# A change to a kernel

A Trainium2 kernel in Tile. Each change is traced through the code before it is run; then its result is given, and at the end why.

## The inputs

From the reference program:

~~~python
kernel_name = 'mk_perceiver_d4_seqx_r4_4fa2cb'
~~~

The reference program's inputs, by name, type and shape:

~~~text
x: float32 [2, 256, 256]
ctx_1024: float32 [2, 4096, 256]
mask_BxS2_ik0: int32 [2, 4096]
L0_xattn_q_w: float32 [256, 256]
L0_xattn_q_b: float32 [256]
L0_xattn_k_w: float32 [256, 256]
L0_xattn_k_b: float32 [256]
L0_xattn_v_w: float32 [256, 256]
L0_xattn_v_b: float32 [256]
L0_attn_w_down_q: float32 [128, 256]
L0_attn_w_down_kv: float32 [128, 256]
L0_attn_w_up_q: float32 [1024, 128]
L0_attn_w_up_k: float32 [1024, 128]
L0_attn_w_up_v: float32 [1024, 128]
L0_attn_w_out: float32 [256, 1024]
L0_attn_ln_scale: float32 [256]
L0_attn_ln_bias: float32 [256]
L0_ffn_w1: float32 [1024, 256]
L0_ffn_conv_w: float32 [1024, 1, 3]
L0_ffn_conv_b: float32 [1024]
L0_ffn_w2: float32 [256, 1024]
L1_xattn_Wq: float32 [256, 256]
L1_xattn_Wk: float32 [256, 256]
L1_xattn_Wv: float32 [256, 256]
L1_xattn_Wo: float32 [256, 256]
L1_attn_Wq: float32 [256, 256]
L1_attn_Wk: float32 [256, 256]
L1_attn_Wv: float32 [256, 256]
L1_attn_Wu: float32 [256, 256]
L1_attn_bu: float32 [256]
L1_ffn_gate_w: float32 [256, 16]
L1_ffn_gate_b: float32 [16]
L1_ffn_shared_wg: float32 [256, 128]
L1_ffn_shared_wu: float32 [256, 128]
L1_ffn_shared_wd: float32 [128, 256]
L1_ffn_experts_wg: float32 [16, 256, 128]
L1_ffn_experts_wu: float32 [16, 256, 128]
L1_ffn_experts_wd: float32 [16, 128, 256]
L2_attn_norm_w: float32 [256]
L2_attn_Wq: float32 [256, 1024]
L2_attn_Wkv: float32 [256, 2048]
L2_attn_Wout: float32 [1024, 256]
L2_attn_Wg: float32 [256, 16]
L2_ffn_W_r: float32 [256, 256]
L2_ffn_W_k: float32 [256, 256]
L2_ffn_W_v: float32 [256, 256]
L2_ffn_mu_r: float32 [256]
L2_ffn_mu_k: float32 [256]
L3_xattn_Wq: float32 [256, 256]
L3_xattn_Wk: float32 [256, 256]
L3_xattn_Wv: float32 [256, 256]
L3_xattn_Wp: float32 [256, 256]
L3_xattn_focusing_factor: float32 []
L3_attn_Wqkv: float32 [256, 768]
L3_attn_bqkv: float32 [768]
L3_attn_Wout: float32 [256, 256]
L3_attn_bout: float32 [256]
L3_ffn_wqkv: float32 [2, 256, 1536]
L3_ffn_q_scale: float32 [2, 64]
L3_ffn_k_scale: float32 [2, 64]
L3_ffn_wo: float32 [2, 512, 256]
L3_ffn_ln_g: float32 [2, 256]
L3_ffn_ln_b: float32 [2, 256]
L3_ffn_w1: float32 [2, 256, 1364]
L3_ffn_b1: float32 [2, 1364]
L3_ffn_w2: float32 [2, 682, 256]
L3_ffn_b2: float32 [2, 256]
~~~

## The kernel

This version passes the check below. Parts that the changes do not touch are left out, as marked.

~~~python
from contextlib import ExitStack, contextmanager, nullcontext
import numpy as np
import concourse.bass as bass
import concourse.tile as tile
from concourse import mybir
from concourse.masks import make_identity
F32 = mybir.dt.float32
BF16 = mybir.dt.bfloat16
I32 = mybir.dt.int32
AF = mybir.ActivationFunctionType
ALU = mybir.AluOpType
AX = mybir.AxisListType
P = 128
NB = 2
S = 256
T = NB * S
NT = T // P
D = 256
ND = D // P
NK = 4096
KC = 512
NKC = NK // KC
H = 16
DH = D // H
HP = 32
NC16 = H * HP // P
NHALF = NC16 // 2
VH = DH + 1
VW = (H - 1) * VH + HP
NG = P // HP
HID = 682
NHC = -(-HID // P)
NEG = -1e30
KEY_OFF = -1e9
MAGIC = 12582912.0
KEEP = 11
# ... lines 37 to 47 stand in the diff
    def banks(self, mm=2, sc=2, acc=2):
        assert mm + 2 * sc + acc <= 8
        with self.tc.tile_pool(name="psum", space=bass.MemoryType.PSUM, reuse_waits="tile") as pool:
            before = self.psum, self.bufs
# ... lines 52 to 62 stand in the diff
        return self.bank("acc", name)
    def sm(self, *shape, dtype=F32, tag=None, name="sm"):
        n = int(np.prod(shape))
        return self.small.tile([P, *shape], dtype, tag=tag or f"sm{n}", name=name)
    def load(self, *names):
        nc = self.nc
        t = self.weights.tile([P, 2048], F32, tag="w", name=f"w_{names[0]}")
        at, parts = 0, []
        for name in names:
            src = self.ins[name]
            n = int(np.prod(src.shape[1:]))
            letters = "abcde"[: len(src.shape) - 1]
            flat = src
            view = t[:, at : at + n]
            if len(letters) > 1:
                flat = src.rearrange(f"p {' '.join(letters)} -> p ({' '.join(letters)})")
                sizes = {c: s for c, s in zip(letters, src.shape[1:])}
                view = view.rearrange(f"p ({' '.join(letters)}) -> p {' '.join(letters)}", **sizes)
            nc.sync.dma_start(out=t[:, at : at + n], in_=flat)
            parts.append(view)
            at += n
        assert at <= 2048, (names, at)
        return parts[0] if len(parts) == 1 else parts
    def vec(self, name, pool=None):
        src = self.ins[name]
        t = (pool or self.const).tile(list(src.shape), F32, name=f"c_{name}", tag=f"c_{name}")
        self.nc.sync.dma_start(out=t, in_=src)
        return t
    def constants(self):
        nc, const = self.nc, self.const
# ... lines 93 to 98 left out
        nc.gpsimd.memset(self.mean_of, 1.0 / D)
        self.eps5 = c([P, 1], "eps5")
        nc.gpsimd.memset(self.eps5, 1e-5)
    def matmuls(self, out, pairs):
        for i, (lhsT, rhs) in enumerate(pairs):
            self.nc.tensor.matmul(out, lhsT=lhsT, rhs=rhs, start=i == 0, stop=i == len(pairs) - 1)
    def copy(self, out, in_):
        self.nc.any.tensor_copy(out, in_)
    def layernorm(self, chunks, name, gamma=None, beta=None, center=True, eps=None):
        nc = self.nc
# ... lines 109 to 127 stand in the diff
                continue
            nc.vector.scalar_tensor_tensor(
                out[:, d, :], chunks[d], gamma[:, d : d + 1], rstd, ALU.mult, ALU.mult
            )
            if beta is not None:
                nc.vector.tensor_scalar_add(out[:, d, :], out[:, d, :], beta[:, d : d + 1])
        return out
    def norm(self, x, name="h"):
        return self.layernorm([x[:, d, :] for d in range(ND)], name)
    def new_x(self, pool=None):
        return (pool or self.stream).tile([P, ND, T], F32, tag="x", name="x", bufs=2)
    def project(self, w, chunks, m):
        ps = self.mm("proj")
        self.matmuls(ps, [(w[:, d, m * P : (m + 1) * P], c) for d, c in enumerate(chunks)])
        return ps
    def add_projection(self, x, w, chunks, bias=None, more=(), pool=None):
        nc = self.nc
        new = self.new_x(pool)
        for m in range(ND):
            ps = self.project(w, chunks, m)
            if bias is None:
                nc.vector.tensor_tensor(new[:, m, :], x[:, m, :], ps, ALU.add)
            else:
                nc.vector.scalar_tensor_tensor(
                    new[:, m, :], ps, bias[:, m : m + 1], x[:, m, :], ALU.add, ALU.add
                )
            for y in more:
                nc.vector.tensor_tensor(new[:, m, :], new[:, m, :], y[:, m, :], ALU.add)
        return new
    def self_attention(self, work, qT, kT, v_of, oT, head_rows, scale, mask=None, causal=False, gates=None):
        nc = self.nc
        per = P // head_rows
        for b in range(NB):
            for c in range(qT.shape[1]):
                o = self.acc("o")
                for i0 in range(0, per, 2):
                    pT = work.tile([P, 2, 2, S], F32, tag="pT", name="pT", bufs=3)
                    for qt in range(2):
# ... lines 166 to 182 left out
                        top = self.sm(2, name="top")
# ... lines 184 to 188 left out
                        for j in range(2):
                            nc.scalar.activation(
# ... lines 191 to 193 left out
                                bias=top[:, j : j + 1],
                                scale=scale,
                                accum_out=r[:, j : j + 1],
# ... lines 197 to 219 left out
                self.copy(oT[:, c, b * S : (b + 1) * S], o[:, :S])
    def values16(self, work, wv, chunks, bias=None):
        nc = self.nc
        v = work.tile([P, NT, H, HP], F32, tag="v16", name="v16", bufs=1)
        nc.gpsimd.memset(v, 0.0)
        for t in range(NT):
            ps = self.mm("v_ps")
            self.matmuls(ps[:, :D], [(c[:, t * P : (t + 1) * P], wv[:, d, :]) for d, c in enumerate(chunks)])
            view = ps[:, :D].rearrange("p (h e) -> p h e", e=DH)
            if bias is None:
                self.copy(v[:, t, :, :DH], view)
# ... lines 231 to 262 stand in the diff
                        nc.vector.tensor_scalar_add(a.qT[:, c, :], ps, q_bias[:, c : c + 1])
                        continue
                    for b in range(NB):
                        at = slice(b * S, (b + 1) * S)
# ... lines 267 to 282 stand in the diff
        NR = NB * NKC
        self.den_row = c([P, P], "den_row")
        for g in range(NG):
            at = g * HP + DH
            nc.vector.tensor_copy(
                self.den_row[:, g * HP : (g + 1) * HP], self.ident[:, at : at + 1].to_broadcast([P, HP])
            )
        self.key_masks = self.tc.dram_tile([2, NR, KC], F32, name="key_masks")
        with self.banks(), self.tc.tile_pool(name="mask", bufs=1) as tmp:
            mi = tmp.tile([NR, KC], I32, name="mask_i", tag="mask_i")
            nc.sync.dma_start(out=mi, in_=self.ins["mask"])
            mf = tmp.tile([NR, KC], F32, name="mask_f", tag="mask_f")
            nc.vector.tensor_copy(mf, mi)
            masks = tmp.tile([NR, 2, KC], F32, name="masks", tag="masks")
            nc.vector.tensor_scalar(masks[:, 0, :], mf, 0.0, KEY_OFF, ALU.is_gt, ALU.mult)
# ... lines 298 to 303 left out
            for b in range(NB):
                for sign, base in ((1, -b * NKC), (-1, b * NKC + NKC - 1)):
                    nc.gpsimd.affine_select(
                        out=rows[:, b, :],
                        in_=rows[:, b, :],
                        pattern=[[0, P]],
                        compare_op=ALU.is_ge,
                        fill=0.0,
                        base=base,
                        channel_multiplier=sign,
# ... lines 314 to 328 left out
    def quantize_tokens(self, work, out, src, rows):
        nc = self.nc
        scale, inverse = self.sm(rows, name="scale"), self.sm(rows, name="inverse")
        nc.vector.tensor_reduce(scale, src, AX.X, ALU.max, apply_absolute_value=True)
# ... lines 333 to 338 left out
    def quantize_weights(self, work, w, n):
        nc = self.nc
        total = self.sm(1, name="w_abs")
        nc.vector.tensor_reduce(total, w, AX.X, ALU.add, apply_absolute_value=True)
        ps = self.mm("w_mean")
        nc.tensor.matmul(ps[:, :1], lhsT=self.ones, rhs=total, start=True, stop=True)
        inverse, scale = self.sm(1, name="w_inv"), self.sm(1, name="w_scale")
# ... lines 346 to 348 left out
        for at in range(0, 2048, 1024):
            part = w[:, at : at + 1024]
            self.quantize(work, part, part, scale, inverse, -1.0, 1.0)
    def to_tokens(self, out, src):
        for t2 in range(0, NT, 2):
            ps = self.mm("tok_ps")
            for t in range(2):
                for d in range(ND):
                    at = (t2 + t) * P
                    self.nc.tensor.transpose(
                        ps[:, (t * ND + d) * P : (t * ND + d + 1) * P], src[:, d, at : at + P], self.ident
                    )
            self.copy(out[:, t2 : t2 + 2, :], ps.rearrange("p (t f) -> p t f", t=2))
    def from_tokens(self, outs, src, n):
        for m in range(0, n, 4):
            k = min(4, n - m)
            ps = self.mm("feat_ps")
            for i in range(k):
                self.nc.tensor.transpose(ps[:, i * P : (i + 1) * P], src[:, (m + i) * P : (m + i + 1) * P], self.ident)
            self.copy(outs(m, k), ps[:, : k * P].rearrange("p (k t) -> p k t", k=k))
# ... lines 369 to 379 stand in the diff
        nc.sync.dma_start(out=ctx, in_=net.ins["ctxT"][b, kc])
        k = self.key_tiles[((2 * b + half) * NKC + kc) % len(self.key_tiles)]
        self.keys[b, half, kc] = k
        rows = k.rearrange("(g r) c n -> g r c n", r=HP)
# ... lines 384 to 390 stand in the diff
            if d == ND - 1:
                if self.k_bias is None:
                    nc.scalar.copy(dense, ps)
                else:
                    nc.scalar.activation(dense, ps, AF.Identity, bias=self.k_bias[:, half : half + 1])
                for i in range(H // 2):
                    g = i % NG * HP
                    nc.sync.dma_start(out=k[g : g + DH, i // NG, :], in_=dense[i * DH : (i + 1) * DH, :])
            yield
        if half:
            return
        v = self.vpool.tile([P, KC // P, VW], F32, name="xv", tag="xv")
        nc.gpsimd.memset(v, 1.0)
# ... lines 404 to 417 stand in the diff
            q0 = b * S + qt * P
            for ci in range(NHALF):
                c = half * NHALF + ci
                for i0 in range(0, NG, 2):
                    sc = self.net.sc("s1")
                    for j in range(2):
                        rows = slice((i0 + j) * HP, (i0 + j + 1) * HP)
                        nc.tensor.matmul(
                            sc[:, j, :], lhsT=self.qT[rows, c, q0 : q0 + P], rhs=k[rows, ci, :], start=True, stop=True
                        )
# ... lines 428 to 433 stand in the diff
        for qt in range(2):
            top = self.tops[qt]
            nc.vector.tensor_reduce(
                top.rearrange("p (h e) -> p h e", e=HP)[:, :, DH], mx[:, qt], AX.X, ALU.max, negate=True
            )
            tp = self.net.mm("top_ps")
            for ci in range(NHALF):
                nc.tensor.transpose(tp[:, ci * P : (ci + 1) * P], top[:, ci * P : (ci + 1) * P], self.net.ident)
# ... lines 442 to 448 stand in the diff
        def scores(ci, t2):
            c = half * NHALF + ci
            pairs = [net.sc("s2") for _ in range(2)]
            for kk in range(2):
                kt = 2 * t2 + kk
                k = self.keys[b, half, kt // (KC // P)]
                at = slice(kt % (KC // P) * P, (kt % (KC // P) + 1) * P)
                for i in range(NG):
                    rows = slice(i * HP, (i + 1) * HP)
                    nc.tensor.matmul(
                        pairs[i // 2][:, i % 2, kk * S : (kk + 1) * S],
                        lhsT=k[rows, ci, at],
                        rhs=self.qT[rows, c, b * S : (b + 1) * S],
                        start=True,
                        stop=True,
                    )
            weights[ci, t2] = []
            for sc in pairs:
                p = self.ppool.tile([P, 2, 2 * S], F32, name="p", tag="p")
                nc.scalar.activation(p, sc, AF.Exp, scale=DH**-0.5)
                weights[ci, t2].append(p)
# ... lines 470 to 475 stand in the diff
                v = self.values[b, kt // (KC // P)]
                for i in range(NG):
                    at = ((half * NHALF + ci) * NG + i) * VH
                    nc.tensor.matmul(
                        self.acc[i * HP : (i + 1) * HP, :S],
                        lhsT=v[:, kt % (KC // P), at : at + HP],
                        rhs=ps[i // 2][:, i % 2, kk * S : (kk + 1) * S],
                        start=kt == 0,
                        stop=kt == NK // P - 1,
# ... lines 485 to 496 stand in the diff
        a = self.ppool.tile([P, S], F32, name="a", tag="a", bufs=2)
# ... lines 498 to 504 stand in the diff
        if self.v_bias is not None:
            nc.vector.tensor_scalar_add(out, out, self.v_bias[:, c : c + 1])
def l0_xattn(net, x):
# ... lines 508 to 516 stand in the diff
    wuq, wuqs = net.load("L0a_wuq", "L0a_wuqs")
    wuk, wuks = net.load("L0a_wuk", "L0a_wuks")
    wout = net.load("L0a_wout")
    g, be = net.vec("L0a_g"), net.vec("L0a_b")
    h0 = net.norm(x)
    h = net.layernorm([h0[:, d, :] for d in range(ND)], "h2", gamma=g, beta=be)
    hc = [h[:, d, :] for d in range(ND)]
    NCH = 8
    with tc.tile_pool(name="l0a", bufs=1) as big, tc.tile_pool(name="l0a_w", bufs=2) as work:
        cos, sin = net.vec("rope_cos", big), net.vec("rope_sin", big)
        lat = []
        for i, w in enumerate((wdq, wdkv)):
            t = big.tile([P, T], F32, name=f"lat{i}", tag=f"lat{i}")
            net.copy(t, net.project(w, hc, 0))
# ... lines 531 to 556 left out
def l0_ffn(net, x):
# ... lines 558 to 560 left out
    NCH = 8
    with tc.tile_pool(name="l0f", bufs=1) as big, tc.tile_pool(name="l0f_w", bufs=2) as work:
# ... lines 563 to 583 left out
        for t in range(NT):
# ... lines 585 to 587 left out
                    sc[:, m // 4, (m % 4) * P : (m % 4 + 1) * P], hid[:, m, t * P : (t + 1) * P], net.ident
                )
            tok = work.tile([P, 1, 1024], F32, tag="tok", name="tok")
            net.copy(tok[:, 0, :], sc.rearrange("p a b -> p (a b)"))
            net.quantize_tokens(work, tok, tok, 1)
            net.from_tokens(lambda m, k: hidq[:, m : m + k, t * P : (t + 1) * P], tok[:, 0, :], NCH)
        return net.add_projection(x, w2, [hidq[:, c, :] for c in range(NCH)])
def l1_xattn(net, x):
# ... lines 596 to 604 stand in the diff
    with tc.tile_pool(name="sa", bufs=1) as big, tc.tile_pool(name="sa_w", bufs=2) as work:
        qk = []
        for n, (w, bias) in enumerate(((wq, qb), (wk, kb))):
            t = big.tile([P, NC16, T], F32, name=f"qk{n}", tag=f"qk{n}")
            for c in range(NC16):
                ps = net.project(w, hc, c)
                if bias is None:
                    net.copy(t[:, c, :], ps)
                else:
                    nc.vector.tensor_scalar_add(t[:, c, :], ps, bias[:, c : c + 1])
            qk.append(t)
        v = net.values16(work, wv, hc, vb)
        oT = big.tile([P, NC16, T], F32, name="oT", tag="oT")
        net.self_attention(work, qk[0], qk[1], lambda t, hd: v[:, t, hd, :], oT, HP, scale, mask=mask)
        return net.add_projection(x, wo, [oT[:, c, :] for c in range(NC16)], bias=ob)
def l1_attn(net, x):
    wq, wk = net.load("L1a_wq", "L1a_wk")
    wv, wo = net.load("L1a_wv", "L1a_wo")
    ob = net.vec("L1a_ob")
    return small_attention(net, x, net.norm(x), wq, wk, wv, wo, 1.0 / 16.0, ob=ob)
def l1_ffn(net, x):
    nc, tc, const = net.nc, net.tc, net.const
    E = 16
# ... lines 628 to 630 left out
    nc.gpsimd.iota(number, pattern=[[1, E]], base=0, channel_multiplier=0, allow_small_or_imprecise_dtypes=True)
    h = net.norm(x)
    hc = [h[:, d, :] for d in range(ND)]
    with tc.tile_pool(name="l1f", bufs=1) as big, tc.tile_pool(name="l1f_w", bufs=2) as work:
# ... lines 635 to 638 left out
        ps = net.mm("gate_ps")
# ... lines 640 to 648 left out
        weight, tops = tile3("weight"), []
        for n in range(2):
            top, first = big.tile([P, NT], F32, name=f"top{n}", tag=f"top{n}"), net.sm(NT, name="first")
# ... lines 652 to 664 left out
        total = net.sm(NT, name="total")
        nc.vector.tensor_tensor(total, tops[0][0], tops[1][0], ALU.add)
        nc.vector.reciprocal(total, total)
        for top, one in tops:
# ... lines 669 to 672 left out
        ps = net.mm("wT_ps")
# ... lines 674 to 678 left out
        accs = [net.acc("moe_acc") for _ in range(ND)]
# ... lines 680 to 706 left out
def l2_xattn(net, x):
# ... lines 708 to 710 left out
    with (
        tc.tile_pool(name="l2x", bufs=1) as big,
        tc.tile_pool(name="l2x_t", bufs=NKC + 2) as cpool,
        tc.tile_pool(name="l2x_n", bufs=3) as npool,
# ... lines 715 to 719 left out
                t = cpool.tile([P, ND, KC], F32, name="ctxT", tag="ctxT")
# ... lines 721 to 769 left out
def l2_attn(net, x):
    nc, tc, const = net.nc, net.tc, net.const
    wq, wk = net.load("L2a_wq"), net.load("L2a_wk")
    wv, wout = net.load("L2a_wv"), net.load("L2a_wout")
    wg = net.vec("L2a_wg")
    nw = net.vec("L2a_nw")
    eps = const.tile([P, 1], F32, name="eps_rms", tag="eps_rms")
# ... lines 777 to 779 left out
    hc = [h[:, d, :] for d in range(ND)]
    NCH = 8
    with tc.tile_pool(name="l2a", bufs=1) as big, tc.tile_pool(name="l2a_w", bufs=2) as work:
# ... lines 783 to 786 left out
        ps = net.mm("gate_ps")
# ... lines 788 to 825 left out
def l2_ffn(net, x):
    nc, tc = net.nc, net.tc
    wr, wk, wv = net.load("L2f_wr", "L2f_wk", "L2f_wv")
# ... lines 829 to 835 left out
    with tc.tile_pool(name="l2f", bufs=1) as big:
        mixed = [big.tile([P, ND, T], F32, name=f"mix{i}", tag=f"mix{i}") for i in range(2)]
        for m in range(ND):
            prev = shifted(net, big, h, m, f"prev{m}")
            for i in range(2):
                t = big.tile([P, T], F32, name="part", tag="part", bufs=2)
                nc.vector.tensor_scalar_mul(t, prev, rest[i][:, m : m + 1])
                nc.vector.scalar_tensor_tensor(
                    mixed[i][:, m, :], h[:, m, :], mu[i][:, m : m + 1], t, ALU.mult, ALU.add
# ... lines 845 to 847 left out
        for m in range(ND):
            ps = net.project(wr, [mixed[0][:, d, :] for d in range(ND)], m)
            nc.scalar.activation(r[:, m, :], ps, AF.Sigmoid)
            ps = net.project(wk, [mixed[1][:, d, :] for d in range(ND)], m)
            nc.scalar.activation(k[:, m, :], ps, AF.Relu)
            nc.vector.tensor_tensor(k[:, m, :], k[:, m, :], k[:, m, :], ALU.mult)
        new = net.new_x()
        for m in range(ND):
            ps = net.project(wv, [k[:, d, :] for d in range(ND)], m)
            nc.vector.tensor_tensor(r[:, m, :], r[:, m, :], ps, ALU.mult)
# ... lines 858 to 879 stand in the diff
        for sign, base in ((1, 0), (-1, DH - 1)):
            nc.gpsimd.affine_select(
                out=sb,
                in_=sb,
                pattern=[[-sign * DH, P // DH], [0, DH]],
                compare_op=ALU.is_ge,
                fill=0.0,
# ... lines 887 to 974 stand in the diff
                den = net.mm("lin_den")
                net.matmuls(den[:, :S], [(km, qT[:, m, at])])
                r = work.tile([P, S], F32, tag="rden", name="rden")
                nc.vector.tensor_scalar_add(r, den[:, :S], 1e-6)
                nc.vector.reciprocal(r, r)
                nc.vector.tensor_tensor(yT[:, m, at], ps[:, :S], r, ALU.mult)
        return net.add_projection(x, wp, [yT[:, d, :] for d in range(ND)])
def keep_if(nc, ap, sign, base, n):
    nc.gpsimd.affine_select(
        out=ap, in_=ap, pattern=[[-sign, n]], compare_op=ALU.is_ge, fill=NEG, base=base, channel_multiplier=sign
    )
def causal_mask(nc, mask, window=None):
    for qt in range(2):
        keep_if(nc, mask[:, qt, :], 1, qt * P, S)
        if window is not None:
            keep_if(nc, mask[:, qt, :], -1, window - qt * P, S)
def l3_attn(net, x):
    nc = net.nc
    wq, wk = net.load("L3a_wq", "L3a_wk")
    wv, wo = net.load("L3a_wv", "L3a_wo")
    qb, kb, vb, ob = (net.vec(f"L3a_{n}b") for n in "qkvo")
    mask = net.const.tile([P, 2, S], F32, name="band", tag="band")
    nc.gpsimd.memset(mask, 0.0)
    for qt in range(2):
# ... lines 999 to 1003 left out
def l3_ffn(net, x):
    nc, tc = net.nc, net.tc
    NH, DHL, NCH = 8, 64, 4
    y = net.norm(x)
    with tc.tile_pool(name="l3f", bufs=1) as big, tc.tile_pool(name="l3f_w", bufs=2) as work:
# ... lines 1009 to 1012 left out
        for layer in range(2):
            n = lambda name: f"L3f{layer}_{name}"
            wq, wk = net.load(n("wq"), n("wk"))
            wv, wo = net.load(n("wv"), n("wo"))
# ... lines 1017 to 1019 left out
            hc = [y[:, 0, :], shifted(net, work, y, 1, "shift_a")]
# ... lines 1021 to 1037 left out
            hc = [h[:, d, :] for d in range(ND)]
# ... lines 1039 to 1067 left out
def rotated(net, work, out, t, ps, scale, table):
    nc = net.nc
    NH, E = 8, 64
    heads = lambda ap: ap.rearrange("p (h e) -> p h e", e=E)
    wide = lambda ap: ap.unsqueeze(1).to_broadcast([P, NH, ap.shape[-1]])
    sq = work.tile([P, NH * E], F32, tag="sq", name="sq")
# ... lines 1074 to 1083 left out
    half = E // 2
    cos, sin = table[:, t % 2, 0, :], table[:, t % 2, 1, :]
    for to, of in ((slice(0, half), slice(half, E)), (slice(half, E), slice(0, half))):
# ... lines 1087 to 1090 left out
BLOCKS = [
# ... lines 1092 to 1094 left out
    l1_xattn,
# ... lines 1096 to 1099 left out
    l2_ffn,
    l3_xattn,
    l3_attn,
    l3_ffn,
]
def perceiver(tc, ins, out):
    with ExitStack() as ctx:
        net = Net(tc, ctx, ins, out)
# ... lines 1108 to 1120 stand in the diff
def head_rows(w):
    out = np.zeros((*w.shape[:-1], H, HP), w.dtype)
    out[..., :DH] = w.reshape(*w.shape[:-1], H, DH)
    return out.reshape(*w.shape[:-1], H * HP)
def per_partition(v):
    return v.reshape(-1, P).T
def head_bias(v, row, value):
    out = np.zeros((H, HP), np.float32)
    if v is not None:
        out[:, :DH] = v.reshape(H, DH)
# ... lines 1131 to 1144 left out
def xpos_tables():
    half = np.arange(0, 64, 2, dtype=np.float32)
# ... lines 1147 to 1150 left out
    base = (half + np.float32(0.4 * 64)) / np.float32(1.4 * 64)
    power = (t - S // 2) / np.float32(64)
    scale = base[None, :] ** power[:, None]
    scale = np.concatenate([scale, scale], -1)
# ... lines 1155 to 1158 left out
def layouts(i):
    a = {}
    a["xT"] = by_rows(i["x"].reshape(T, D).T)
    ctx = i["ctx_1024"]
# ... lines 1163 to 1205 left out
    wq, wk, wv = np.split(i["L3_attn_Wqkv"], 3, -1)
# ... lines 1207 to 1233 left out
    ins = {
        name: nc.dram_tensor(f"in_{name}", a.shape, mybir.dt.from_np(a.dtype), kind="ExternalInput").ap()
        for name, a in arrays.items()
    }
# ... lines 1238 to 1242 left out
~~~

## The check

Each version is built for the chip and then run in the instruction-level simulator with its race detector on. The run must end, and the outputs must be finite and agree with the reference within bounds. A version can fail by a data race, a semaphore race, a deadlock, NaN or inf, wrong values, a read of memory that it has not written, or a refusal by the build. The simulator fills memory that was never written with NaN and refuses most reads of bytes that still belong to an earlier tile. Tile gives a tile its slot at its first write; tiles of one tag take their slots in the order in which the code first writes them, while other ready work may be reordered; a deadlock over slots is found when the kernel is built. The race detector takes semaphore waits and drains, with what follows from them, as order. Queue order serves between TensorE's matmuls and transposes, except in the row-tile case below; on another engine it does not order a compute instruction's write after an earlier compute instruction's read, whatever the distance. It also counts as data races, when nothing orders them, two engines on one PSUM bank and 32-partition quadrant, reads included; two matmuls from different row tiles of one tiling mode into one bank and quadrant; and two Pool instructions in which different Q7 cores both read or both write the same 16 partitions, the cores being counted from each operand's start partition. A wait on an engine's compute instruction covers its earlier compute instructions. Most reads of SBUF or PSUM bytes last written under another tensor's name are refused, padding included.

## Change 1, to the kernel above

~~~diff
--- before.py
+++ after.py
@@ -37,11 +37,12 @@
 class Net:
     def __init__(self, tc, ctx, ins, out):
         self.tc, self.nc, self.ins, self.out = tc, tc.nc, ins, out
-        self.psum, self.bufs = None, {}
+        self.psum, self.temp, self.bufs = None, None, {}
+        self.turn, self.acc_in_use = False, False
         pool = lambda name, **k: ctx.enter_context(tc.tile_pool(name=name, **k))
         self.const = pool("const", bufs=1)
         self.stream = pool("stream", bufs=2)
-        self.weights = pool("weights", bufs=4)
+        self.weights = pool("weights", bufs=3)
         self.small = pool("small", bufs=6)
         self.constants()
     @contextmanager
@@ -52,11 +53,18 @@
             self.psum, self.bufs = pool, dict(mm=mm, sc=sc, acc=acc)
             yield
             self.psum, self.bufs = before
+    @contextmanager
+    def stage(self):
+        with self.banks(), self.tc.tile_pool(name="temp", bufs=2, reuse_waits="tile") as self.temp:
+            yield
     def bank(self, tag, name):
         shape = [P, 2, 512] if tag == "sc" else [P, 512]
         return self.psum.tile(shape, F32, tag=tag, name=name, bufs=self.bufs[tag])
     def mm(self, name="mm"):
-        return self.bank("mm" if self.bufs["mm"] else "acc", name)
+        return self.bank("mm", name)
+    def spare(self, name):
+        self.turn = not self.turn and not self.acc_in_use
+        return self.bank("acc" if self.turn else "mm", name)
     def sc(self, name="sc"):
         return self.bank("sc", name)
     def acc(self, name="acc"):
@@ -109,19 +117,19 @@
         if center:
             mean = self.mm("mean")
             self.matmuls(mean, [(self.mean_of, x) for x in chunks])
-            xc = self.stream.tile([P, ND, T], F32, tag="xc", name="xc", bufs=1)
+            xc = self.temp.tile([P, ND, T], F32, tag="xc", name="xc", bufs=1)
             for d in range(ND):
                 nc.vector.tensor_tensor(xc[:, d, :], chunks[d], mean, ALU.subtract)
             chunks = [xc[:, d, :] for d in range(ND)]
-        sq = self.stream.tile([P, ND, T], F32, tag="sq", name="sq", bufs=1)
+        sq = self.temp.tile([P, ND, T], F32, tag="sq", name="sq", bufs=1)
         for d in range(ND):
             nc.scalar.activation(sq[:, d, :], chunks[d], AF.Square)
         var = self.mm("var")
         self.matmuls(var, [(self.mean_of, sq[:, d, :]) for d in range(ND)])
-        rstd = self.stream.tile([P, T], F32, tag="rstd", name="rstd")
+        rstd = self.temp.tile([P, T], F32, tag="rstd", name="rstd")
         nc.scalar.activation(rstd, var, AF.Sqrt, bias=self.eps5 if eps is None else eps)
         nc.vector.reciprocal(rstd, rstd)
-        out = self.stream.tile([P, ND, T], F32, tag=name, name=name, bufs=1)
+        out = self.temp.tile([P, ND, T], F32, tag=name, name=name, bufs=1)
         for d in range(ND):
             if gamma is None:
                 nc.vector.tensor_tensor(out[:, d, :], chunks[d], rstd, ALU.mult)
@@ -231,32 +239,18 @@
             else:
                 nc.vector.tensor_tensor(v[:, t, :, :DH], view, bias.rearrange("p (h e) -> p h e", e=DH), ALU.add)
         return v
-    def context_attention(self, x, h, q_bias, k_bias, v_bias, wq, wk, wv, wo, layer, alive=None):
+    def context_attention(self, x, q_bias, k_bias, v_bias, wq, wk, wv, wo, layer, alive=None):
         nc, tc = self.nc, self.tc
-        with (
-            self.banks(mm=0, sc=3, acc=2),
-            tc.tile_pool(name="xa", bufs=1) as big,
-            tc.tile_pool(name="xa_ctx", bufs=2) as cpool,
-            tc.tile_pool(name="xa_v", bufs=NKC + 2) as vpool,
-            tc.tile_pool(name="xa_p", bufs=4) as ppool,
-        ):
-            a = ContextAttention(self, layer, cpool, vpool, ppool)
-            a.qT = big.tile([P, NC16, T], F32, name="xa_qT", tag="qT")
-            a.aT = big.tile([P, NC16, T], F32, name="xa_aT", tag="aT")
+        with tc.tile_pool(name="xa", bufs=1) as big, tc.tile_pool(name="xa_ctx", bufs=2) as cpool:
+            a = ContextAttention(self, layer, big, cpool)
             a.wk, a.wv, a.k_bias, a.v_bias = wk, wv, k_bias, v_bias
-            for i in range(2):
-                t = big.tile([P, NHALF * P], F32, name=f"xa_top{i}", tag=f"top{i}")
-                nc.gpsimd.memset(t, 0.0)
-                a.tops.append(t)
-            for i in range(NKC + 2):
-                t = big.tile([P, NHALF, KC], F32, name=f"xa_k{i}", tag=f"k{i}")
-                nc.gpsimd.memset(t, 1.0)
-                a.key_tiles.append(t)
             units = [(b, half) for b in range(NB) for half in range(2)]
             chunks = iter([a.project_keys(*u, kc) for u in units for kc in range(NKC)])
-            with tc.manual_schedule(engines={mybir.EngineType.PE}):
-                for _ in range(2):
-                    run(next(chunks))
+            with self.stage(), tc.manual_schedule(engines={mybir.EngineType.PE}):
+                begun = [next(chunks) for _ in range(2)]
+                for chunk in begun:
+                    run(chunk, ND)
+                h = self.norm(x)
                 for c in range(NC16):
                     ps = self.project(wq, [h[:, d, :] for d in range(ND)], c)
                     if alive is None:
@@ -267,16 +261,30 @@
                         nc.vector.tensor_scalar(
                             a.qT[:, c, at], ps[:, at], q_bias[:, c : c + 1], alive[:, b : b + 1], ALU.add, ALU.mult
                         )
-                for b, half in units:
+            with (
+                self.banks(mm=1, sc=3, acc=1),
+                tc.tile_pool(name="xa_v", bufs=NKC + 1) as vpool,
+                tc.tile_pool(name="xa_p", bufs=4) as ppool,
+                tc.tile_pool(name="focus", bufs=3) as fpool,
+                tc.manual_schedule(engines={mybir.EngineType.PE}),
+            ):
+                a.vpool, a.ppool = vpool, ppool
+                for chunk in begun:
+                    run(chunk)
+                focused = self.focus.take_in(layer, fpool)
+                for (b, half), n_in in zip(units, (2, 3, 1, 2)):
                     mx = self.small.tile([P, 2, H // 2, NKC], F32, tag="mx", name="mx", bufs=2)
+                    aside = self.focus.project(n_in)
                     for kc in range(NKC):
-                        more = next(chunks, iter(())) if kc + 1 < NKC else iter(())
-                        a.first_scores(b, half, kc, mx, more)
-                    more = next(chunks, iter(()))
-                    run(more, ND)
+                        more = next(chunks, iter(())) if kc + 2 <= NKC else iter(())
+                        a.first_scores(b, half, kc, mx, more, aside, n_in)
+                    run(aside)
                     a.shift_queries(b, half, mx)
-                    a.weigh(b, half, more)
-            return self.add_projection(x, wo, [a.aT[:, c, :] for c in range(NC16)])
+                    a.weigh(b, half, chunks, focused)
+                run(focused)
+                self.focus.add_up()
+            with self.stage():
+                return self.add_projection(x, wo, [a.aT[:, c, :] for c in range(NC16)])
     def context_constants(self):
         nc, const = self.nc, self.const
         c = lambda shape, name, dtype=F32: const.tile(shape, dtype, name=name, tag=name)
@@ -369,11 +377,125 @@
 def run(steps, n=None):
     for _ in steps if n is None else zip(range(n), steps):
         pass
+FOCUS_STEPS = DH + 1
+class Focus:
+    def __init__(self, net):
+        self.net, self.nc = net, net.nc
+        const, nc = net.const, net.nc
+        src = net.ins["L3x_wkv"]
+        self.wkv = const.tile(list(src.shape), F32, name="wkv", tag="wkv")
+        nc.sync.dma_start(out=self.wkv, in_=src)
+        self.power = net.vec("L3x_ff")
+        self.eps = const.tile([P, 1], F32, name="eps6", tag="eps6")
+        nc.gpsimd.memset(self.eps, 1e-6)
+        self.rank0 = const.tile([P, DH], BF16, name="rank0", tag="rank0")
+        nc.gpsimd.iota(
+            self.rank0, pattern=[[-1, DH]], base=DH - 1, channel_multiplier=0, allow_small_or_imprecise_dtypes=True
+        )
+        self.kv = [const.tile([P, ND, P + 1], F32, name=f"kv{b}", tag=f"kv{b}") for b in range(NB)]
+    def magnitudes(self, y, total, t, ps):
+        self.nc.scalar.activation(y[:, t, :], ps, AF.Prelu, alpha=-0.01, accum_out=total[:, t : t + 1])
+    def weigh(self, y, total):
+        nc = self.nc
+        top, norm = (self.net.sm(NT, name=n) for n in ("f_top", "f_norm"))
+        nc.scalar.activation(y, y, AF.Ln, bias=self.eps)
+        nc.gpsimd.tensor_scalar(y, y, self.power[:, 0:1], 1.0, ALU.mult, ALU.mult)
+        nc.vector.tensor_reduce(top, y, AX.X, ALU.max, negate=True)
+        for t in range(NT):
+            nc.scalar.activation(
+                y[:, t, :], y[:, t, :], AF.Exp, bias=top[:, t : t + 1], accum_out=norm[:, t : t + 1]
+            )
+        factor = self.net.sm(NT, name="f_factor", tag="f_factor")
+        nc.vector.tensor_scalar(factor, total, 1.0 / D, 1e-6, ALU.mult, ALU.add)
+        nc.vector.reciprocal(norm, norm)
+        nc.vector.tensor_tensor(factor, factor, norm, ALU.mult)
+        return factor
+    def sparsify(self, pool, y, factor):
+        nc = self.nc
+        NH = NT * H
+        w = y.rearrange("p t (h e) -> p (t h) e", e=DH)
+        rank = pool.tile([P, NH, DH], BF16, tag="rank", name="rank", bufs=1)
+        nc.vector.tensor_copy(rank, self.rank0.unsqueeze(1).to_broadcast([P, NH, DH]))
+        yield
+        for s in range(1, DH):
+            n = DH - s
+            ge = pool.tile([P, NH, DH], BF16, tag="ge", name="ge", bufs=2)
+            nc.vector.tensor_tensor(ge[:, :, :n], w[:, :, :n], w[:, :, s:], ALU.is_ge)
+            nc.vector.tensor_tensor(rank[:, :, s:], rank[:, :, s:], ge[:, :, :n], ALU.add)
+            nc.vector.tensor_tensor(rank[:, :, :n], rank[:, :, :n], ge[:, :, :n], ALU.subtract)
+            yield
+        flat = y.rearrange("p t d -> p (t d)")
+        nc.vector.scalar_tensor_tensor(
+            flat, rank.rearrange("p h e -> p (h e)"), float(KEEP), flat, ALU.is_lt, ALU.mult
+        )
+        for t in range(NT):
+            nc.vector.tensor_scalar_mul(y[:, t, :], y[:, t, :], factor[:, t : t + 1])
+        yield
+    def take_in(self, b, pool):
+        self.b, self.pool, self.waiting, self.done, self.n_in = b, pool, [], None, 0
+        return self.steps(pool)
+    def steps(self, pool):
+        for kc in range(NKC):
+            y, factor, v = self.waiting.pop(0)
+            steps = self.sparsify(pool, y, factor)
+            for n, _ in enumerate(steps):
+                if n == DH // 2:
+                    self.add_up()
+                elif n == FOCUS_STEPS - 1:
+                    self.done = kc, y, v
+                yield
+    def add_up(self):
+        if not self.done:
+            return
+        (kc, k, v), self.done = self.done, None
+        nc = self.nc
+        ps = self.net.spare("kv_sum")[:, : ND * (P + 1)].rearrange("p (m e) -> p m e", m=ND)
+        for m in range(ND):
+            for t in range(NT):
+                nc.tensor.matmul(
+                    ps[:, m, :], lhsT=k[:, t, m * P : (m + 1) * P], rhs=v[:, t, m, :], start=t == 0, stop=t == NT - 1
+                )
+        kv = self.kv[self.b]
+        if kc == 0:
+            nc.vector.tensor_copy(kv, ps)
+        else:
+            nc.vector.tensor_tensor(kv, kv, ps, ALU.add)
+    def project(self, n):
+        net, nc = self.net, self.nc
+        self.add_up()
+        for kc in range(self.n_in, self.n_in + n):
+            ctx = self.pool.tile([P, ND, KC], F32, name="f_ctx", tag="f_ctx", bufs=1)
+            nc.sync.dma_start(out=ctx, in_=net.ins["ctxT"][self.b, kc])
+            y = self.pool.tile([P, NT, D], F32, name="fy", tag="fy")
+            v = self.pool.tile([P, NT, ND, P + 1], F32, name="fv", tag="fv")
+            nc.gpsimd.memset(v[:, :, :, P : P + 1], 1.0)
+            total = net.sm(NT, name="f_total", tag="f_total")
+            for t in range(NT):
+                ps = net.spare("kv_ps")
+                for d in range(ND):
+                    at = slice(t * P, (t + 1) * P)
+                    nc.tensor.matmul(ps, lhsT=ctx[:, d, at], rhs=self.wkv[:, d, :], start=d == 0, stop=d == ND - 1)
+                    if d == ND - 1:
+                        self.magnitudes(y, total, t, ps[:, :D])
+                        nc.scalar.copy(v[:, t, :, :P], ps[:, D:].rearrange("p (m e) -> p m e", m=ND))
+                    if d == ND - 1 and t == NT - 1:
+                        self.waiting.append((y, self.weigh(y, total), v))
+                    yield
+        self.n_in += n
 class ContextAttention:
-    def __init__(self, net, layer, cpool, vpool, ppool):
-        self.net, self.nc, self.layer = net, net.nc, layer
-        self.cpool, self.vpool, self.ppool = cpool, vpool, ppool
+    def __init__(self, net, layer, big, cpool):
+        self.net, self.nc, self.layer, self.cpool = net, net.nc, layer, cpool
+        self.qT = big.tile([P, NC16, T], F32, name="xa_qT", tag="qT")
+        self.aT = big.tile([P, NC16, T], F32, name="xa_aT", tag="aT")
         self.tops, self.key_tiles, self.keys, self.values = [], [], {}, {}
+        for i in range(2):
+            t = big.tile([P, NHALF * P], F32, name=f"xa_top{i}", tag=f"top{i}")
+            self.nc.gpsimd.memset(t, 0.0)
+            self.tops.append(t)
+        for i in range(NKC + 1):
+            t = big.tile([P, NHALF, KC], F32, name=f"xa_k{i}", tag=f"k{i}")
+            self.nc.gpsimd.memset(t, 1.0)
+            self.key_tiles.append(t)
     def project_keys(self, b, half, kc):
         net, nc = self.net, self.nc
         ctx = self.cpool.tile([P, ND, KC], F32, name="ctxT", tag="ctxT")
@@ -384,7 +506,7 @@
         mask = net.key_masks[self.layer, b * NKC + kc]
         nc.sync.dma_start(out=rows[:, DH + 1], in_=mask.unsqueeze(0).unsqueeze(0).to_broadcast([NG, NHALF, KC]))
         dense = self.cpool.tile([P, KC], F32, name="k_dense", tag="k_dense")
-        ps = net.mm("k_ps")
+        ps = net.spare("k_ps")
         for d in range(ND):
             at = slice(half * P, (half + 1) * P)
             nc.tensor.matmul(ps, lhsT=self.wk[:, d, at], rhs=ctx[:, d, :], start=d == 0, stop=d == ND - 1)
@@ -404,14 +526,14 @@
         self.values[b, kc] = v
         heads = v[:, :, : H * VH].rearrange("p k (h e) -> p k h e", e=VH)
         for k2 in range(0, KC // P, 2):
-            ps = net.mm("v_ps")
+            ps = net.spare("v_ps")
             for kk in range(2):
                 at = slice((k2 + kk) * P, (k2 + kk + 1) * P)
                 net.matmuls(ps[:, kk * D : (kk + 1) * D], [(ctx[:, d, at], self.wv[:, d, :]) for d in range(ND)])
                 if kk == 1:
                     nc.scalar.copy(heads[:, k2 : k2 + 2, :, :DH], ps.rearrange("p (k h e) -> p k h e", k=2, e=DH))
                 yield
-    def first_scores(self, b, half, kc, mx, more):
+    def first_scores(self, b, half, kc, mx, more, aside, n_in):
         nc = self.nc
         k = self.keys[b, half, kc]
         for qt in range(2):
@@ -428,6 +550,9 @@
                     h0 = ci * NG + i0
                     nc.vector.tensor_reduce(mx[:, qt, h0 : h0 + 2, kc], sc, AX.X, ALU.max)
                 run(more, 1 if half or (qt + ci) % 2 else 2)
+                step = (kc - 1) * 2 * NHALF + qt * NHALF + ci
+                pieces = lambda n: max(n, 0) * n_in * NT * ND // ((NKC - 1) * 2 * NHALF)
+                run(aside, pieces(step + 1) - pieces(step))
         run(more)
     def shift_queries(self, b, half, mx):
         nc = self.nc
@@ -442,7 +567,7 @@
             q0 = b * S + qt * P
             q = self.qT[:, half * NHALF : (half + 1) * NHALF, q0 : q0 + P]
             nc.vector.tensor_tensor(q, q, tp[:, : NHALF * P].rearrange("p (c q) -> p c q", c=NHALF), ALU.add)
-    def weigh(self, b, half, more):
+    def weigh(self, b, half, chunks, focused):
         net, nc = self.net, self.nc
         steps = [(ci, t2) for ci in range(NHALF) for t2 in range(NK // P // 2)]
         weights = {}
@@ -470,6 +595,7 @@
         def values(ci, t2):
             if t2 == 0:
                 self.acc = net.acc("attn_acc")
+                net.acc_in_use = True
             ps = weights.pop((ci, t2))
             for kk in range(2):
                 kt = 2 * t2 + kk
@@ -485,12 +611,17 @@
                     )
             if 2 * t2 + 2 == NK // P:
                 self.normalize(b, half * NHALF + ci)
+        more = iter(())
         for n, step in enumerate(steps):
             scores(*step)
             if n:
                 values(*steps[n - 1])
-            next(more, None)
+            if n == len(steps) // 2 + NKC // 2:
+                more = next(chunks, iter(()))
+            run(more, 1)
+            run(focused, 2 * FOCUS_STEPS * (n + 1) // len(steps) - 2 * FOCUS_STEPS * n // len(steps))
         values(*steps[-1])
+        net.acc_in_use = False
         run(more)
     def normalize(self, b, c):
         net, nc = self.net, self.nc
@@ -498,7 +629,7 @@
         nc.vector.tensor_copy(a, self.acc[:, :S])
         den = net.mm("den")
         nc.tensor.matmul(den[:, :S], lhsT=net.den_row, rhs=a, start=True, stop=True)
-        r = self.ppool.tile([P, S], F32, name="rden", tag="rden", bufs=2)
+        r = self.ppool.tile([P, S], F32, name="rden", tag="rden", bufs=1)
         nc.vector.reciprocal(r, den[:, :S])
         out = self.aT[:, c, b * S : (b + 1) * S]
         nc.vector.tensor_tensor(out, a, r, ALU.mult)
@@ -508,9 +639,7 @@
     wq, wk = net.load("L0x_wq", "L0x_wk")
     wv, wo = net.load("L0x_wv", "L0x_wo")
     qb, kb, vb = net.vec("L0x_qb"), net.vec("L0x_kb"), net.vec("L0x_vb")
-    with net.banks():
-        h = net.norm(x)
-    return net.context_attention(x, h, qb, kb, vb, wq, wk, wv, wo, 0)
+    return net.context_attention(x, qb, kb, vb, wq, wk, wv, wo, 0)
 def l0_attn(net, x):
     nc, tc = net.nc, net.tc
     wdq, wdkv, wuv = net.load("L0a_wdq", "L0a_wdkv", "L0a_wuv")
@@ -596,9 +725,7 @@
     wq, wk = net.load("L1x_wq", "L1x_wk")
     wv, wo = net.load("L1x_wv", "L1x_wo")
     qb = net.vec("row17")
-    with net.banks():
-        h = net.norm(x)
-    return net.context_attention(x, h, qb, None, None, wq, wk, wv, wo, 1, net.alive)
+    return net.context_attention(x, qb, None, None, wq, wk, wv, wo, 1, net.alive)
 def small_attention(net, x, h, wq, wk, wv, wo, scale, qb=None, kb=None, vb=None, ob=None, mask=None):
     nc, tc = net.nc, net.tc
     hc = [h[:, d, :] for d in range(ND)]
@@ -858,22 +985,11 @@
             nc.vector.tensor_tensor(new[:, m, :], r[:, m, :], x[:, m, :], ALU.add)
         return new
 def l3_xattn(net, x):
-    nc, tc, const = net.nc, net.tc, net.const
-    wkv = net.load("L3x_wkv")
+    nc, tc, focus = net.nc, net.tc, net.focus
     wq, wp = net.load("L3x_wq", "L3x_wp")
-    power = net.vec("L3x_ff")
-    eps = const.tile([P, 1], F32, name="eps6", tag="eps6")
-    nc.gpsimd.memset(eps, 1e-6)
-    NH = NT * H
-    rank0 = const.tile([P, DH], BF16, name="rank0", tag="rank0")
-    nc.gpsimd.iota(rank0, pattern=[[-1, DH]], base=DH - 1, channel_multiplier=0, allow_small_or_imprecise_dtypes=True)
     h = net.norm(x)
     hc = [h[:, d, :] for d in range(ND)]
-    with (
-        tc.tile_pool(name="l3x", bufs=1) as big,
-        tc.tile_pool(name="l3x_c", bufs=3) as cpool,
-        tc.tile_pool(name="l3x_w", bufs=2) as work,
-    ):
+    with tc.tile_pool(name="l3x", bufs=1) as big, tc.tile_pool(name="l3x_w", bufs=2) as work:
         same = big.tile([P, P], F32, name="same", tag="same")
         sb = same.rearrange("p (h e) -> p h e", e=DH)
         nc.gpsimd.memset(same, 1.0 / NK)
@@ -887,88 +1003,25 @@
                 base=base,
                 channel_multiplier=sign,
             )
-        def focus(views):
-            y = work.tile([P, NT, D], F32, tag="fy", name="fy")
-            z = work.tile([P, NT, D], F32, tag="fz", name="fz")
-            for g, view in enumerate(views):
-                at = slice(2 * g, 2 * g + 2)
-                nc.scalar.activation(z[:, at, :], view, AF.Identity, bias=eps, scale=-0.01)
-                nc.vector.scalar_tensor_tensor(y[:, at, :], view, 1e-6, z[:, at, :], ALU.add, ALU.max)
-            total, top, norm = (net.sm(NT, name=n) for n in ("f_total", "f_top", "f_norm"))
-            nc.vector.tensor_reduce(total, y, AX.X, ALU.add)
-            nc.scalar.activation(z, y, AF.Ln)
-            nc.vector.tensor_scalar_mul(z, z, power[:, 0:1])
-            nc.vector.tensor_reduce(top, z, AX.X, ALU.max, negate=True)
-            for t in range(NT):
-                nc.scalar.activation(
-                    y[:, t, :], z[:, t, :], AF.Exp, bias=top[:, t : t + 1], accum_out=norm[:, t : t + 1]
-                )
-            nc.vector.reciprocal(norm, norm)
-            nc.vector.tensor_tensor(norm, norm, total, ALU.mult)
-            for t in range(NT):
-                nc.vector.tensor_scalar(y[:, t, :], y[:, t, :], norm[:, t : t + 1], 1.0 / D, ALU.mult, ALU.mult)
-            w = y.rearrange("p t (h e) -> p (t h) e", e=DH)
-            rank = work.tile([P, NH, DH], BF16, tag="rank", name="rank")
-            nc.vector.tensor_copy(rank, rank0.unsqueeze(1).to_broadcast([P, NH, DH]))
-            for s in range(1, DH):
-                n = DH - s
-                ge = work.tile([P, NH, DH], BF16, tag="ge", name="ge")
-                nc.vector.tensor_tensor(ge[:, :, :n], w[:, :, :n], w[:, :, s:], ALU.is_ge)
-                nc.vector.tensor_tensor(rank[:, :, s:], rank[:, :, s:], ge[:, :, :n], ALU.add)
-                nc.vector.tensor_tensor(rank[:, :, :n], rank[:, :, :n], ge[:, :, :n], ALU.subtract)
-            out = work.tile([P, NT, D], F32, tag="fout", name="fout")
-            nc.vector.scalar_tensor_tensor(
-                out.rearrange("p t d -> p (t d)"),
-                rank.rearrange("p h e -> p (h e)"),
-                float(KEEP),
-                y.rearrange("p t d -> p (t d)"),
-                ALU.is_lt,
-                ALU.mult,
-            )
-            return out
+        q = big.tile([P, NT, D], F32, name="q", tag="q")
+        total = net.sm(NT, name="f_total", tag="f_total")
+        for t in range(NT):
+            at = slice(t * P, (t + 1) * P)
+            ps = net.mm("q_ps")
+            net.matmuls(ps[:, :D], [(c[:, at], wq[:, d, :]) for d, c in enumerate(hc)])
+            focus.magnitudes(q, total, t, ps[:, :D])
+        run(focus.sparsify(work, q, focus.weigh(q, total)))
         qT = big.tile([P, ND, T], F32, name="qT", tag="qT")
-        views = []
-        for g in range(2):
-            sc = net.sc("q_ps")
-            for t in range(2):
-                at = slice((2 * g + t) * P, (2 * g + t + 1) * P)
-                net.matmuls(sc[:, t, :D], [(c[:, at], wq[:, d, :]) for d, c in enumerate(hc)])
-            views.append(sc[:, :, :D])
-        q = focus(views)
         for t in range(NT):
             net.from_tokens(lambda m, k: qT[:, m : m + k, t * P : (t + 1) * P], q[:, t, :], ND)
         yT = big.tile([P, ND, T], F32, name="yT", tag="yT")
         for b in range(NB):
-            accs = [net.acc("kv_acc") for _ in range(ND)]
-            for kc in range(NKC):
-                c = cpool.tile([P, ND, KC], F32, name="ctxT", tag="ctxT")
-                nc.sync.dma_start(out=c, in_=net.ins["ctxT"][b, kc])
-                v = work.tile([P, NT, ND, P + 1], F32, tag="v", name="v")
-                nc.gpsimd.memset(v[:, :, :, P : P + 1], 1.0)
-                views = []
-                for g in range(2):
-                    sc = net.sc("kv_ps")
-                    for t in range(2):
-                        at = slice((2 * g + t) * P, (2 * g + t + 1) * P)
-                        net.matmuls(sc[:, t, :], [(c[:, d, at], wkv[:, d, :]) for d in range(ND)])
-                    for t in range(2):
-                        nc.scalar.copy(v[:, 2 * g + t, :, :P], sc[:, t, D:].rearrange("p (m e) -> p m e", m=ND))
-                    views.append(sc[:, :, :D])
-                k = focus(views)
-                for t in range(NT):
-                    for m in range(ND):
-                        nc.tensor.matmul(
-                            accs[m][:, : P + 1],
-                            lhsT=k[:, t, m * P : (m + 1) * P],
-                            rhs=v[:, t, m, :],
-                            start=kc == 0 and t == 0,
-                            stop=kc == NKC - 1 and t == NT - 1,
-                        )
             for m in range(ND):
                 kv = work.tile([P, P], F32, tag="kv", name="kv")
                 km = work.tile([P, P], F32, tag="km", name="km")
-                nc.vector.scalar_tensor_tensor(kv, same, NK / S, accs[m][:, :P], ALU.mult, ALU.mult)
-                nc.vector.tensor_scalar_mul(km, same, accs[m][:, P : P + 1])
+                of = focus.kv[b][:, m, :]
+                nc.vector.scalar_tensor_tensor(kv, same, NK / S, of[:, :P], ALU.mult, ALU.mult)
+                nc.vector.tensor_scalar_mul(km, same, of[:, P : P + 1])
                 at = slice(b * S, (b + 1) * S)
                 ps = net.mm("lin_ps")
                 net.matmuls(ps[:, :S], [(kv, qT[:, m, at])])
@@ -1108,13 +1161,14 @@
         x = net.new_x()
         net.nc.sync.dma_start(out=x, in_=ins["xT"])
         net.context_constants()
+        net.focus = Focus(net)
         for block in BLOCKS:
-            with nullcontext() if block in (l0_xattn, l1_xattn) else net.banks():
+            with nullcontext() if block in (l0_xattn, l1_xattn) else net.stage():
                 x = block(net, x)
-        y = net.stream.tile([P, NT, D], F32, tag="xc", name="y", bufs=1)
-        with net.banks():
+        with net.stage():
+            y = net.temp.tile([P, NT, D], F32, tag="y", name="y", bufs=1)
             net.to_tokens(y, x)
-        net.nc.sync.dma_start(out=out.rearrange("(t p) d -> p t d", p=P), in_=y)
+            net.nc.sync.dma_start(out=out.rearrange("(t p) d -> p t d", p=P), in_=y)
 def by_rows(w):
     k, m = w.shape
     return w.reshape(k // P, P, m).transpose(1, 0, 2)
~~~

### Trace

1. The hunks, in order.
 - `Net.__init__`: new `temp`, `turn`, `acc_in_use`; pool `weights` goes from 4 to 3 slots.
 - `stage()` adds a pool `temp`; `mm()` always takes tag "mm"; `spare()` alternates between tags "acc" and "mm".
 - `layernorm` tiles move from `stream` to `temp`.
 - `context_attention`: first stage with default banks, then `banks(mm=1, sc=3, acc=1)`; values have `NKC + 1` slots; a focus pool with 3 slots is added; PE order is manual.
 - `Focus`: tiles f_ctx, fy, fv, rank, ge; `kv` in const; its steps are interleaved with the attention.
 - `ContextAttention`: 9 key tiles; `spare` for k_ps and v_ps; `aside` steps in `first_scores`; `chunks` and `focused` in `weigh`; rden has 1 slot.
 - Blocks: l3_xattn reads `focus.kv`; the final `y` moves to `temp`.

2. `weights` with 3 slots. l0_attn loads four tiles: wdq group, wuq group, wuk group, wout. The fourth needs the release of one of the first three. Does the wait block the loads of `g` and `be` behind it? Tile may schedule other ready work, and only PE is pinned (in `context_attention`), so those loads can go first; the first three tiles' readers do not need wout in the printed lines. Lines 531 to 556 are left out, so nothing more is claimed.

3. Arithmetic of `Focus`. Before, y = max(x + 1e-6, -0.01x + 1e-6). Now `AF.Prelu, alpha=-0.01` gives max(x, -0.01x), and `Ln` takes `bias=self.eps`. The total lacks D · 1e-6, which `1.0 / D, 1e-6, ALU.mult, ALU.add` restores. The ranking is done before the per-token positive factor, so order within a head is kept. The suspicion of wrong values closes. The `gpsimd.tensor_scalar` operands are all SBUF, so the PSUM ban on GpSimd in the Trainium skill's PSUM page is not touched.

4. Focus slots. `sparsify` yields 1 + 15 + 1 = 17 times, equal to `FOCUS_STEPS`. Each `weigh` runs 34 steps, two chunks. Projections are 2, 3, 1, 2, eight in all. At unit 1, chunk 1 is `done`, and `project` begins with `self.add_up()`, so three slots are then free for chunks 2 to 4. At unit 2, chunk 4 waits and one is added. Three slots suffice, and `waiting.pop(0)` never meets an empty list.

5. Key tiles. Next unit's chunk 0 uses the ninth tile; chunk 1 reuses the tile of the current unit's chunk 0. It starts at n = 32 // 2 + 8 // 2 = 20, that is ci=1, t2=4, kt=8. Chunk 0 covers kt 0 to 3, last scored at n=17. The values of that chunk were last read at n=18. Both reuses are ordered by the code.

6. PSUM groups held across yields. Tags "mm" and "acc" now have one bank each. `project_keys` yields after each half of a group: k open, k close, v open, v close, v open, v close (half 0). `Focus.project` yields after each matmul: kv_ps opens at d=0 and closes at d=1. Can two groups that are open at once get the same tag? `self.turn = not self.turn and not self.acc_in_use` toggles on every call, regardless of which bank is still held, so the trips must be run by hand.

7. Starting values. `turn` is False. The two begun k_ps take acc, mm; their four v_ps take acc, mm, acc, mm. `turn` is False. In unit 0 with `acc_in_use` False, kc=0 runs k, v, v: acc, mm, acc. No aside step comes at kc=0, since `max(n, 0)` is 0.

8. Aside pace in unit 0. n_in=2, NT=4, ND=2, NKC=8, NHALF=2, so pieces(n) = 16n // 28. The increments for steps s = 0 to 6 are 0, 1, 0, 1, 0, 1, 1, and then repeat. `run(more, ...)` takes 2, 1, 1, 2 at the four positions p0 to p3, each before the aside run.

9. Trips.
 - kc=1: p0 k in mm, closed. p1 v opens in acc, kv0 opens in mm. p2 v closes. p3 second v in acc, closed; kv0 closes. No clash.
 - kc=2 (s=4..7: 0,1,1,0): k mm; v acc; kv1 mm, closed at p2; v acc. No clash.
 - kc=3 (s=8..11: 1,0,1,0): k mm; kv2 opens in acc; v opens in mm; both close at p2; v acc. No clash.
 - kc=4 (s=12..15: 1,1,0,1): k mm; kv3 acc; v mm; kv3 closes at p1 and v at p2; p3 second v in acc, closed, then kv4 opens in mm and stays open.
 - kc=5 (s=16..19: 0,1,0,1): p0 k in acc, closed, no aside. p1 `run(more, 1)` reaches v_ps, and `spare` turns to mm, where kv4 is open. Only after it does the aside run issue kv4's d=1 matmul.

10. Does anything shift that parity? `mm()` leaves `turn` alone; `add_up` returns at `if not self.done` during the first scores of unit 0; `weigh` in `Focus` allocates no bank; `shift_queries` comes after kc=7. The more chunk at kc=5 is kc 7 of half 0, so it does have v groups. The clash stands.

11. Consequence. v_ps's first matmul is the first write of a new "mm" tile, with `bufs=1`. It needs the release of kv4's tile, which depends on kv4's d=1 matmul and on the `magnitudes` and `scalar.copy` reads after it. Under `tc.manual_schedule(engines={mybir.EngineType.PE})` the d=1 matmul follows v_ps's matmul on PE. Each waits on the other. Could reordering rescue it? The pinned engine is exactly PE, and both instructions are on PE; ACT's freedom does not help, because kv4's bank is not yet complete. The Trainium skill's TensorE page says matmuls start and complete in program order, so the chip gives no escape either.

12. Remaining places. `acc_in_use` is set at the first `values` call, after `scores`; from then on `spare` gives only mm, where `den` also lives, but `weigh`'s more groups can be open over a step and `normalize` or `add_up` could ask for mm. In unit 0 the more of n=20 is half 1: k opens at n=20 and closes at n=21, while `add_up` comes at its own step; this lies after the point already found. The SBUF total cannot be formed because const tiles are left out.

13. Weighing. The arithmetic, the slots of focus, keys and values all close. The slot cycle at kc=5 of the first unit follows from fixed counts and does not depend on timing; it should be reported when the kernel is built. The remaining doubts are whether the manual order is strict and whether unseen const space overflows first. The forecast is a deadlock over the single "mm" bank, between v_ps and the half-finished kv_ps.

Verdict before the run: it deadlocks (chance of passing: 8 in 100).

### Result

The version deadlocked.

~~~text
DeadlockException: Deadlock detected!
Tile fv_1948 (needed by I-1949, InstMemset from kernel.py::471) is waiting for a slot of tag 'fv' (without tag= or offset=, a tile's tag is its name) of pool 'focus' (bufs=3); all of that tag's slots are held by fv_1805, fv_391, fv_641.
Tile w_L0a_wuq_5886 (needed by I-5887, InstDMACopy from kernel.py::89) is waiting for a slot of tag 'w' of pool 'weights' (bufs=3); all of that tag's slots are held by w_L0a_wdq_5882, w_L0x_wq_127, w_L0x_wv_130.
Tile xv_2844 (needed by I-2845, InstMemset from kernel.py::525) is waiting for a slot of tag 'xv' (without tag= or offset=, a tile's tag is its name) of pool 'xa_v' (bufs=9); all of that tag's slots are held by xv_2139, xv_260, xv_274, xv_321, xv_383, xv_456, xv_525, xv_592, xv_678.
Tile f_ctx_1802 (needed by I-1803, InstDMACopy from kernel.py::468) is waiting for a slot of tag 'f_ctx' (without tag= or offset=, a tile's tag is its name) of pool 'focus' (bufs=1); all of that tag's slots are held by f_ctx_638.
Tile ctxT_1374 (needed by I-1375, InstDMACopy from kernel.py::502) is waiting for a slot of tag 'ctxT' (without tag= or offset=, a tile's tag is its name) of pool 'xa_ctx' (bufs=2); all of that tag's slots are held by ctxT_654, ctxT_721.
Tile v_ps_680 (needed by I-681, InstMatmult from kernel.py::112) is waiting for a slot of tag 'mm' of pool 'psum' (bufs=1); all of that tag's slots are held by kv_ps_644.
Tile rank_2245 (needed by I-2246, InstTensorCopy from kernel.py::418) is waiting for a slot of tag 'rank' (without tag= or offset=, a tile's tag is its name) of pool 'focus' (bufs=1); all of that tag's slots are held by rank_1271.
If the tiles on a line above must be live at the same time, raise bufs= for their tag or give some of them another tag.
  line 1293, in kernel: with tile.TileContext(nc) as tc:
~~~

## Trying a fix

Steps 9 and 11 found it: `v_ps_680` waits for the one `mm` slot, held by `kv_ps_644`; the other lines follow. Alternation must yield to separate banks. Unit 1's `weigh` hides a second clash: `add_up` takes `mm` at n=24, with the second `v_ps` open.

~~~diff
--- before.py
+++ after.py
@@ -39,5 +39,5 @@
         self.tc, self.nc, self.ins, self.out = tc, tc.nc, ins, out
         self.psum, self.temp, self.bufs = None, None, {}
-        self.turn, self.acc_in_use = False, False
+        self.acc_in_use = False
         pool = lambda name, **k: ctx.enter_context(tc.tile_pool(name=name, **k))
         self.const = pool("const", bufs=1)
@@ -64,6 +64,5 @@
         return self.bank("mm", name)
     def spare(self, name):
-        self.turn = not self.turn and not self.acc_in_use
-        return self.bank("acc" if self.turn else "mm", name)
+        return self.bank("mm" if self.acc_in_use else "acc", name)
     def sc(self, name="sc"):
         return self.bank("sc", name)
@@ -507,5 +506,5 @@
         nc.sync.dma_start(out=rows[:, DH + 1], in_=mask.unsqueeze(0).unsqueeze(0).to_broadcast([NG, NHALF, KC]))
         dense = self.cpool.tile([P, KC], F32, name="k_dense", tag="k_dense")
-        ps = net.spare("k_ps")
+        ps = net.mm("k_ps")
         for d in range(ND):
             at = slice(half * P, (half + 1) * P)
@@ -527,5 +526,5 @@
         heads = v[:, :, : H * VH].rearrange("p k (h e) -> p k h e", e=VH)
         for k2 in range(0, KC // P, 2):
-            ps = net.spare("v_ps")
+            ps = net.mm("v_ps")
             for kk in range(2):
                 at = slice((k2 + kk) * P, (k2 + kk + 1) * P)
@@ -619,5 +618,5 @@
             if n == len(steps) // 2 + NKC // 2:
                 more = next(chunks, iter(()))
-            run(more, 1)
+            run(more, 2)
             run(focused, 2 * FOCUS_STEPS * (n + 1) // len(steps) - 2 * FOCUS_STEPS * n // len(steps))
         values(*steps[-1])
~~~

In `first_scores` the key and value groups use `mm` and the focus groups `acc`, so neither waits for the other. In `weigh`, two pieces a step close every group before `add_up` or `den` takes `mm`. Key and value tiles reused from n=20 were last read by n=18. Less alternation costs no correctness. Left-out lines, three `weights` slots, the SBUF total and races that the deadlock hid remain as risks; a pass is more likely than not. Chance of passing: 72 in 100.

The patched version stopped with an error in the simulator.

~~~text
NotImplementedError: the simulator doesn't model ACTIVATE function Prelu
~~~

### A second try, on top of the first

The first fault is gone: the patched version was built and reached the simulator, so the deadlock over `mm` no longer hides this one. The message says that the simulator does not model `Prelu`. Change 1 brought it in, in `magnitudes`, which serves `Focus.project` and the queries of `l3_xattn`; no other printed line names it. A repair has to supply max(x, -0.01x) and its row sum through functions that the simulator models, such as those that the former `focus` used. `AF.Identity` with `scale=-0.01` writes the negated part into `y`, a Vector maximum joins it with `ps`, and a `tensor_reduce` fills the column of `total`. Only one Vector input lies in PSUM. The epsilon stays in `Ln` and in `factor`. Mending `magnitudes` serves both callers.

~~~diff
--- before.py
+++ after.py
@@ -394,5 +394,8 @@
         self.kv = [const.tile([P, ND, P + 1], F32, name=f"kv{b}", tag=f"kv{b}") for b in range(NB)]
     def magnitudes(self, y, total, t, ps):
-        self.nc.scalar.activation(y[:, t, :], ps, AF.Prelu, alpha=-0.01, accum_out=total[:, t : t + 1])
+        nc = self.nc
+        nc.scalar.activation(y[:, t, :], ps, AF.Identity, scale=-0.01)
+        nc.vector.tensor_tensor(y[:, t, :], ps, y[:, t, :], ALU.max)
+        nc.vector.tensor_reduce(total[:, t : t + 1], y[:, t, :], AX.X, ALU.add)
     def weigh(self, y, total):
         nc = self.nc
~~~

The three instructions compute what `Prelu` with `alpha=-0.01` and `accum_out` was meant to give, with functions that the earlier kernel already ran. No tile is added, so the slot and space totals stay as built. The bank of `kv_ps` is now read by the Scalar and the Vector engine, whose accesses Tile serializes. The PE order is unchanged. Races or wrong values elsewhere may still show, as no run has yet finished. Chance of passing: 84 in 100.

The patched version passed the check.

The run confirms that the patched version builds, ends and agrees with the reference (it was not run on a chip). The patch cures the deadlock for the check: key or value groups and focus groups are no longer open at once under one tag. In `weigh` they still share `mm`, one after the other. It gives up the alternation in `spare` and the single `Prelu` instruction with its sum. No run tested `run(more, 2)` alone, so its need rests on the count. The second try only answers a limit of the simulator: it computes the same magnitudes, and no message shows a fault of `Prelu` that a chip would meet.

## Why change 1 failed

The deciding rule comes from the code, with the message: a tag with one slot cannot hold two open groups under a fixed PE order. Before the change no focus group ran beside `v_ps`: the focus work stood in `l3_xattn`, and with mm=0 `mm()` drew `k_ps` and `v_ps` from the two "acc" banks.

The second fault has its own rule, from the first try's result: the check can only run activation functions that its simulator models. The former `focus` kept to such functions. That message does not speak against the arithmetic of `Prelu`.

On a chip. The build stops while the instructions are being ordered, so no program exists and nothing reaches a chip.

The trace in hindsight. Steps 6 to 11 decided it, and their recount holds. Only the words of step 6 that `turn` toggles on every call are too wide: while `acc_in_use` is True it stays False, as step 12 implies. No trip up to the clash is touched, since the flag is still False there. The result settles the doubt whether the PE order is strict, and that the slots run out before any SBUF refusal. Step 2 rested on left-out lines; the pass bears out that three `weights` slots suffice. Step 12 feared a clash in `weigh` without placing it; the first try gave it a place, which no run showed separately. Step 3 weighed the arithmetic of `Prelu` but not whether the simulator can run it, and the deadlock hid that until the first try. With the maximum formed by other instructions, the patched version agrees with the reference, which supports the rest of step 3.

To carry over. When interleaved generators yield with a PSUM group half open under a pinned PE order, list which groups are open at each allocation and check that no tag is asked for another slot while all its slots are held by groups whose remaining matmuls come later in that order; a toggle that ignores what is held does not ensure it. Check too that the simulator models each newly used activation function, since a fault in the build can hide that.
